# Reordering of the work around the hand-over from batch 0 to batch 1 in the fp32 adaLN block kernel

A Trainium2 kernel in Tile, reviewed for correctness before it was run.

## The reference

~~~python
import numpy as np
import jax
import jax.numpy as jnp
def _softmax(x, axis=-1):
    return jax.nn.softmax(x, axis=axis)
def _gelu(x):
    return jax.nn.gelu(x, approximate=True)
def _silu(x):
    return jax.nn.silu(x)
def _sigmoid(x):
    return jax.nn.sigmoid(x)
def _layernorm(x, axis=-1, eps=1e-05):
    m = jnp.mean(x, axis=axis, keepdims=True)
    v = jnp.var(x, axis=axis, keepdims=True)
    return (x - m) / jnp.sqrt(v + eps)
def _scatter_add(tgt, idx, src, axis=0):
    return tgt.at[idx].add(src)
def _segment_sum(src, seg, n):
    return jax.ops.segment_sum(src, seg, n)
kernel_name = 'mk_adaln_d1_jaxref_r4_e0b12a'
def setup_inputs(seed: int=0):
    np.random.seed(seed)
    _w = jnp.asarray
    def _L0_attn_setup():
        import jax, jax.numpy as jnp
        import numpy as np
        key = jax.random.key(seed)
        k1, k2, k3 = jax.random.split(key, 3)
        N, S, D = (8, 512, 256)
        x = jax.random.normal(k1, (N, S, D), dtype=jnp.float32)
        std = np.sqrt(2.0 / D).astype(np.float32)
        w_lhs = jax.random.normal(k2, (1, 1, D), dtype=jnp.float32) * std
        w_rhs = jax.random.normal(k3, (1, 1, D), dtype=jnp.float32) * std
        return {'x': x, 'w_lhs': w_lhs, 'w_rhs': w_rhs}
    _L0_attn_in = _L0_attn_setup()
    def _L0_ffn_setup():
        import jax, jax.numpy as jnp
        import numpy as np
        HIDDEN = 256
        INTER = 1024
        key = jax.random.key(seed)
        k1, k2, k3, k4, k5 = jax.random.split(key, 5)
        hidden_states = jax.random.normal(k1, (4, 512, HIDDEN), dtype=jnp.float32)
        W1 = jax.random.normal(k2, (HIDDEN, INTER), dtype=jnp.float32) * (1.0 / np.sqrt(HIDDEN))
        b1 = jax.random.normal(k3, (INTER,), dtype=jnp.float32) * 0.02
        W2 = jax.random.normal(k4, (INTER, HIDDEN), dtype=jnp.float32) * (1.0 / np.sqrt(INTER))
        b2 = jax.random.normal(k5, (HIDDEN,), dtype=jnp.float32) * 0.02
        return {'hidden_states': hidden_states, 'W1': W1, 'b1': b1, 'W2': W2, 'b2': b2}
    _L0_ffn_in = _L0_ffn_setup()
    _L0_c = _w((lambda *s: np.random.randn(*s).astype(np.float32) * 0.05)(8, 256))
    _L0_wmod = _w((lambda *s: np.random.randn(*s).astype(np.float32) * 0.05)(256, 6 * 256) * 256 ** (-0.5))
    _d = {'L0_attn_x': _L0_attn_in['x'], 'L0_attn_w_lhs': _L0_attn_in['w_lhs'], 'L0_attn_w_rhs': _L0_attn_in['w_rhs'], 'L0_ffn_W1': _L0_ffn_in['W1'], 'L0_ffn_b1': _L0_ffn_in['b1'], 'L0_ffn_W2': _L0_ffn_in['W2'], 'L0_ffn_b2': _L0_ffn_in['b2'], 'L0_c': _L0_c, 'L0_wmod': _L0_wmod}
    _x0 = _d['L0_attn_x']
    _d['L0_attn_x'] = jax.random.normal(jax.random.fold_in(jax.random.key(seed), 1), (8, 1024, 256), dtype=_x0.dtype)
    del _x0
    return _d
def reference(L0_attn_x, L0_attn_w_lhs, L0_attn_w_rhs, L0_ffn_W1, L0_ffn_b1, L0_ffn_W2, L0_ffn_b2, L0_c, L0_wmod):
    def _L0_attn_ref(x, w_lhs, w_rhs):
        import jax, jax.numpy as jnp
        import numpy as np
        lhs = x * w_lhs
        rhs = x * w_rhs
        scores = jnp.einsum('nsd,ntd->nst', lhs, rhs)
        attn = jax.nn.softmax(scores, axis=2)
        return jnp.einsum('nst,ntd->nsd', attn, x)
    def _L0_ffn_ref(hidden_states, W1, b1, W2, b2):
        import jax, jax.numpy as jnp
        import numpy as np
        HIDDEN = 256
        INTER = 1024
        h = jax.nn.relu(jnp.einsum('bsh,hi->bsi', hidden_states, W1) + b1)
        return jnp.einsum('bsi,ih->bsh', h, W2) + b2
    x = L0_attn_x
    mod = (_silu(L0_c) @ L0_wmod).reshape(L0_c.shape[0], 6, 1, -1)
    sa, ca, ga, sb, cb, gb = (mod[:, 0], mod[:, 1], mod[:, 2], mod[:, 3], mod[:, 4], mod[:, 5])
    ga = (2 * (ga >= 0) - 1) * jnp.maximum(jnp.abs(ga), 0.25)
    gb = (2 * (gb >= 0) - 1) * jnp.maximum(jnp.abs(gb), 0.25)
    h = _layernorm(x, axis=-1) * (1 + ca) + sa
    x = x + ga * _L0_attn_ref(h, L0_attn_w_lhs, L0_attn_w_rhs)
    h = _layernorm(x, axis=-1) * (1 + cb) + sb
    x = x + gb * _L0_ffn_ref(h, L0_ffn_W1, L0_ffn_b1, L0_ffn_W2, L0_ffn_b2)
    return x
_drawn_inputs = setup_inputs
def setup_inputs(seed=0):
    import zlib
    import numpy as np
    out = dict(_drawn_inputs(seed))
    spreads = {}
    factors = {'L0_attn_w_lhs': 8.0, 'L0_attn_w_rhs': 8.0, 'L0_ffn_b1': 8.0, 'L0_ffn_b2': 8.0}
    for name, (base, spread) in spreads.items():
        noise = np.random.default_rng([zlib.crc32(name.encode()), seed]).standard_normal(out[name].shape)
        drawn = base * np.exp(spread * noise) if base else spread * noise
        out[name] = jnp.asarray(drawn.astype(out[name].dtype))
    for name, factor in factors.items():
        out[name] = (out[name] * factor).astype(out[name].dtype)
    return out
~~~

## The kernel before

This version passed the check below.

Parts that the change does not touch are left out, as marked.

~~~python
from collections import deque
from contextlib import ExitStack
import concourse.bass as bass
import concourse.tile as tile
from concourse import mybir
from concourse.bass import ds, ts
from concourse.masks import make_identity
from concourse._compat import with_exitstack
from concourse.hw_specs import get_activation_tables
F32 = mybir.dt.float32
AF = mybir.ActivationFunctionType
ALU = mybir.AluOpType
AX = mybir.AxisListType
PSUM = bass.MemoryType.PSUM
P = 128
EPS = 1e-5
GATE_MIN = 0.25
TABLE = list(get_activation_tables("trn2")).index("natural_log_exp_and_others")
@with_exitstack
def adaln_block_kernel(
    ctx: ExitStack,
    tc: tile.TileContext,
# ... lines 23 to 32 left out
):
    nc = tc.nc
    B, S, D = x.shape
    INTER = W1.shape[1]
    NT = S // P
    ND = D // P
    NI = INTER // P
    HALF = 512
    TH = HALF // P
    H2 = HALF // 2
    NH = NI // 2
    V = 32
    NV = P // V
    DX = D + 4
    const = ctx.enter_context(tc.tile_pool(name="const", bufs=1))
    two = ctx.enter_context(tc.tile_pool(name="two", bufs=2))
    work = ctx.enter_context(tc.tile_pool(name="work", bufs=3))
    ps_s = ctx.enter_context(tc.tile_pool(name="ps_s", bufs=2, space=PSUM))
    ps_t = ctx.enter_context(tc.tile_pool(name="ps_t", bufs=2, space=PSUM))
    ps_a = ctx.enter_context(tc.tile_pool(name="ps_a", bufs=4, space=PSUM))
    dram = ctx.enter_context(tc.tile_pool(name="dram", bufs=1, space=bass.MemoryType.DRAM))
    last = {}
    def pin(first):
        for ins in nc.cur_bb.bb.instructions[first:]:
            before = last.get(ins.engine)
            if before is not None:
                tc.add_manual_dep(
# ... lines 60 to 69 left out
    def load_x(b, g, queue=nc.scalar):
        x_t[b, g] = two.tile([P, TH, D], F32, tag="x", name=f"x_{b}_{g}", bufs=6)
# ... lines 72 to 76 left out
    early_d = two.tile([P, 4, D], F32, tag="X", name="early_d", bufs=1)
# ... lines 78 to 80 left out
    for g in range(2):
        x_t[0, g] = two.tile([P, TH, D], F32, tag="x", name=f"x_0_{g}", bufs=6)
# ... lines 83 to 87 left out
    wm = two.tile([P, ND, 6 * D], F32, tag="f", name="wm", bufs=1)
# ... lines 89 to 99 left out
    w1 = const.tile([P, ND, INTER], F32, name="w1")
    w2 = const.tile([P, NI, D], F32, name="w2")
# ... lines 102 to 105 left out
    early_a = two.tile([P, 2, HALF], F32, tag="Y", name="early_a", bufs=1)
    early_b = two.tile([P, 8, D], F32, tag="ft", name="early_b", bufs=1)
    zeros, sign = early_a[:, 0], early_a[:B, 1].rearrange("b (j d) -> b j d", d=D)
    nc.vector.memset(zeros, 0.0)
    early_c = two.tile([P, 4, D], F32, tag="hT", name="early_c", bufs=1)
    rows_sb = early_c[:B]
    ident = const.tile([P, P], F32, name="ident")
    make_identity(nc, ident)
    eps = const.tile([P, 1], F32, name="eps")
    nc.gpsimd.memset(eps, EPS)
    nc.gpsimd.memset(early_c, 0.0)
    def warm(n):
        pw = ps_s.tile([P, HALF], F32, tag="s", name=f"pw_{n}")
# ... lines 119 to 127 left out
    pt_c = ps_t.tile([P, HALF], F32, tag="t", name="pt_c")
    NC_ = ND * B
    for k in range(ND):
        nc.tensor.transpose(pt_c[:, ts(k, B)], c_sb[:, ts(k, P)], ident[:B, :B])
    scT = const.tile([P, ND, B], F32, name="scT")
    scf = scT.rearrange("p k b -> p (k b)")
    den = const.tile([P, NC_], F32, name="den")
# ... lines 135 to 141 left out
    cols = const.tile([P, NI + 2 * ND], F32, name="cols")
    def columns(src, at):
        n = src.shape[0]
        pv = ps_t.tile([P, HALF], F32, tag="t", name=f"pt_v{at}")
# ... lines 146 to 152 left out
    def mod_rows(part, parts):
        pm = ps_a.tile([P, HALF], F32, tag="a", name=f"pmr_{part}")
# ... lines 155 to 166 left out
    def mod_columns(part):
        pc = ps_a.tile([P, HALF], F32, tag="a", name=f"pmc_{part}")
# ... lines 169 to 174 left out
    sides = const.tile([P, 2, 2, ND, B], F32, name="sides")
# ... lines 176 to 184 left out
    def rows_tile(b):
        rows_t[b] = two.tile([P, 2, D], F32, tag="rows", name=f"rows_{b}")
# ... lines 187 to 189 left out
    def stats(mv, t, src, name):
        st = work.tile([P, nc.vector.BN_STATS_DIM], F32, tag="st", name=f"st_{name}")
        nc.vector.bn_stats(st, src)
        nc.vector.bn_aggr(mv[:, t, :], st)
    def rstd_of(mv, tag, name):
        r = work.tile([P, TH], F32, tag=tag, name=name)
# ... lines 196 to 200 left out
    def prepare_start(b):
        xg_t[b] = two.tile([P, NT, DX], F32, tag="xg", name=f"xg_{b}")
        nc.gpsimd.memset(xg_t[b][:, :, D : D + 1], 1.0)
    def prepare_stats(b, g, tiles=range(TH)):
        if tiles[0] == 0:
            mv = work.tile([P, TH, 2], F32, tag="mva", name=f"mva_{b}_{g}")
# ... lines 207 to 212 left out
    def prepare_norm(b, g, tiles=range(TH)):
        mv, r = pre[b, g]
        if b > 0:
            shift = work.tile([P, TH], F32, tag="rs", name=f"rs_{b}_{g}")
# ... lines 217 to 234 left out
    def move(out, blocks, m, name, hurry=True):
        D_ = dram.tile([NV, V, NV, NT * V], F32, tag="D", name=f"D_{name}", bufs=3)
        D_ = D_[:, :, :, 0:m]
# ... lines 238 to 247 left out
    def turn_blocks(src, name, X=None):
        T = two.tile([P, NV, NT * V], F32, tag="T", name=f"T_{name}", bufs=3)
# ... lines 250 to 254 left out
        if X is None:
            X = two.tile([P, NV, NT * V], F32, tag="X", name=f"X_{name}", bufs=1)
# ... lines 257 to 262 left out
    def prepare_turn_apart(b, g, side):
        tag = "lr"[side] + "T"
        T = two.tile([P, ND, HALF], F32, tag=tag, name=f"{tag}_{b}_{g}", bufs=2)
# ... lines 266 to 272 left out
    def prepare_turn(b, g, vector=True):
        xg, pts = xg_t[b], []
        lT = lT_t[b, g] = two.tile([P, ND, HALF], F32, tag="lT", name=f"lT_{b}_{g}", bufs=2)
        rT = rT_t[b, g] = two.tile([P, ND, HALF], F32, tag="rT", name=f"rT_{b}_{g}", bufs=2)
        rows = lambda T, k: T[:, k, :].rearrange("p (t a v) -> p t a v", a=NV, v=V)
        for k in range(ND):
            if b > 0:
                pt = pre[b, g][:, k]
            else:
                pt = ps_t.tile([P, HALF], F32, tag="t", name=f"pth_{b}_{g}_{k}")
# ... lines 283 to 313 left out
    def direct(b, i, parts=range(S // HALF)):
        if i == 0 and parts[0] == 0:
            sc_t[b] = two.tile([P, NT, NV, NT, V], F32, tag="sc", name=f"sc_{b}", bufs=1)
        for n in parts:
# ... lines 318 to 320 left out
            psc = ps_s.tile([P, HALF], F32, tag="s", name=f"psc_{b}_{i}_{n}")
# ... lines 322 to 333 left out
    def mirror(b, i):
# ... lines 335 to 340 left out
        T = two.tile([P, NV, NT * V], F32, tag="T", name=f"Tm_{b}_{i}", bufs=3)
        T = T.rearrange("p b m -> p (b m)")[:, : NV * n * V].rearrange(
# ... lines 343 to 352 left out
    def mirror_first(i):
        sc = first_scores()
        j = i + 1
        while j < NT:
            n = min(TH, NT - j)
            pool, tag = (ps_t, "t") if j == i + 1 else (ps_a, "a")
            pt = pool.tile([P, HALF], F32, tag=tag, name=f"ptm_{i}_{j}")
# ... lines 360 to 367 left out
    def row_max(b, i):
        m = work.tile([P, 1], F32, tag="m", name=f"m_{b}_{i}")
        nc.vector.tensor_reduce(m, score_row(b, i), AX.XY, ALU.max)
        max_t[b, i] = m
    def max_turn(b, i):
        pm = ps_t.tile([P, HALF], F32, tag="t", name=f"pm_{b}_{i}")
        nc.tensor.transpose(pm[:, :P], max_t.pop((b, i)).to_broadcast([P, P]), ident)
        pT_t[b, i] = pm
    def subtract(b, i):
        pm = pT_t.pop((b, i))
        pT = work.tile([P, NT, P], F32, tag="pT", name=f"pT_{b}_{i}")
# ... lines 379 to 388 left out
    def mvb_of(b, g):
        if (b, g) not in mvb_t:
            mvb_t[b, g] = work.tile([P, TH, 2], F32, tag="mvb", name=f"mvb_{b}_{g}")
        return mvb_t[b, g]
    def product(b, i, parts=(0, 1)):
        pT = pT_t[b, i]
        if 0 in parts:
            po_t[b, i] = ps_a.tile([P, HALF], F32, tag="a", name=f"po_{b}_{i}")
# ... lines 397 to 407 left out
    def product_out(b, i):
        po = po_t.pop((b, i))
        g, j = divmod(i, TH)
        rl = work.tile([P, 1], F32, tag="rl", name=f"rl_{b}_{i}")
# ... lines 412 to 415 left out
    XS = D - P + 1
    tsum = const.tile([P, 4, TH, P + 4], F32, name="tsum")
# ... lines 418 to 428 left out
    def pair_begin(b, i, between=None):
        W = work.tile([P, 2, D + 4], F32, tag="W", name=f"W_{b}_{i}", bufs=1)
        pp = ps_a.tile([P, HALF], F32, tag="a", name=f"pp_{b}_{i}")
# ... lines 432 to 435 left out
        ):
            for t in range(TH):
# ... lines 438 to 440 left out
                )
            if between and h == 0:
                between()
        nc.scalar.copy(W[:, 1, rows], pp[:, 0:XS])
# ... lines 445 to 449 left out
    def left_sum(b, i):
        s1 = two_t["s1"] = work.tile([P, TH, P], F32, tag="s1", name=f"s1_{b}_{i}", bufs=1)
# ... lines 452 to 461 left out
    def pair_end(b, i):
        (s2, s4), (s3, a22) = halves(pT_t.pop((b, i))), halves(pT_t.pop((b, i + 1)))
        s1 = two_t.pop("s1")
        pq = ps_a.tile([P, HALF], F32, tag="a", name=f"pq_{b}_{i}")
        pr = ps_a.tile([P, HALF], F32, tag="a", name=f"pr_{b}_{i}")
# ... lines 467 to 479 left out
    def pair_out(b, i):
# ... lines 481 to 491 left out
        rl = work.tile([P, 2], F32, tag="rl2", name=f"rl_{b}_{i}", bufs=1)
# ... lines 493 to 497 left out
        ):
# ... lines 499 to 501 left out
            )
    def pair_stats(b, i):
        two_t.pop((b, i))
        for t in (i, i + 1):
# ... lines 506 to 511 left out
    def later(out, in0, row, op):
        queue.append(lambda: nc.gpsimd.tensor_tensor(out, in0, row, op))
    def ffn_rstd(b, g):
        mv = mvb_t.pop((b, g))
        ffn["r", g] = mv, rstd_of(mv, "rb", f"rb_{b}_{g}")
    def ffn_norm(b, g):
        mv, r = ffn.pop(("r", g))
        X = two.tile([P, NV, NT * V], F32, tag="X", name=f"X_f{b}_{g}", bufs=1)
        xn = X.rearrange("p a m -> p (a m)").rearrange("p (j d) -> p j d", d=D)
        if b + g > 0:
            shift = work.tile([P, TH], F32, tag="rs", name=f"rs_f{b}_{g}")
# ... lines 523 to 548 left out
    def ffn_turn(b, g):
        hT = two.tile([P, ND, HALF], F32, tag="hT", name=f"hT_{b}_{g}", bufs=1)
        split = lambda T: T.rearrange("p (t a v) -> p t a v", a=NV, v=V)
        if (b, g) == (0, 0):
            xn, X = ffn.pop(("xn", g))[0], []
            for k in range(ND):
                pt = ps_t.tile([P, HALF], F32, tag="t", name=f"ptx_{b}_{g}_{k}")
# ... lines 556 to 558 left out
        else:
            X = ffn.pop(("X", g))
            X = [X[:, k] for k in range(ND)]
# ... lines 562 to 569 left out
        hs = two.tile([P, 3, H2], F32, tag="hs", name=f"hs_{b}_{g}", bufs=1)
# ... lines 571 to 582 left out
    def pair_products(b, g, c, between=None):
        if c == 0:
            ffn["f"] = two.tile([P, NI, HALF], F32, tag="f", name=f"f_{b}_{g}", bufs=1)
            if b < B - 1:
                ffn["ft"] = two.tile([P, 3, NH, H2], F32, tag="ft", name=f"ft_{b}_{g}", bufs=1)
# ... lines 588 to 591 left out
        pa = ps_a.tile([P, HALF], F32, tag="a", name=f"pa_{b}_{g}_{c}")
        pb = pool.tile([P, HALF], F32, tag=tag, name=f"pb_{b}_{g}_{c}")
        pc = ps_a.tile([P, HALF], F32, tag="a", name=f"pc_{b}_{g}_{c}")
        mm(pa[:, lo], w1[:, 0, n], hT[:, 0, lo])
        mm(pa[:, hi], s1, hs[:, 0])
        tag, bufs = ("s1", 1) if b == B - 1 and c % 3 == 2 else ("kept", 2)
        kept = work.tile([P, HALF], F32, tag=tag, name=f"kept_{b}_{g}_{c}", bufs=bufs)
        nc.scalar.copy(kept, pa)
# ... lines 600 to 606 left out
    def pair_sums(b, g, c):
        pa, pb, pc, kept = pairs[c]
        f = ffn["f"]
        u = work.tile([P, H2], F32, tag="u", name=f"u_{b}_{g}_{c}", bufs=2)
# ... lines 611 to 649 left out
    def y_first(b, g, between=None):
        Y = ffn["Y"] = two.tile([P, 2, HALF], F32, tag="Y", name=f"Y_{b}_{g}", bufs=1)
        f, ft = ffn["f"], ffn["ft"]
        ya = ps_a.tile([P, HALF], F32, tag="a", name=f"ya_{b}_{g}")
        yb = ps_a.tile([P, HALF], F32, tag="a", name=f"yb_{b}_{g}")
# ... lines 655 to 668 left out
    def y_second(b, g, between=None):
        f, ft = ffn["f"], ffn["ft"]
        yc = ps_a.tile([P, HALF], F32, tag="a", name=f"yc_{b}_{g}")
        yd = ps_a.tile([P, HALF], F32, tag="a", name=f"yd_{b}_{g}")
# ... lines 673 to 685 left out
    def y_gate(b):
        Y = ffn["Y"]
# ... lines 688 to 692 left out
    def y_turn(b, g, hurry=False):
        Y = ffn["Y"]
        T = two.tile([P, NV, NT * V], F32, tag="T", name=f"T_y{b}_{g}", bufs=3)
# ... lines 696 to 700 left out
        Y = Y.rearrange("p h r -> p (h r)").rearrange("p (b m) -> p b m", b=NV)
# ... lines 702 to 712 left out
    def load_last():
        last_ = two.tile([P, NT, NV, NT, V], F32, tag="sc", name="w2g", bufs=1)
# ... lines 715 to 727 left out
    def second(b, a, parts=(0, 1)):
        w2g, f = ffn["w2g"], ffn["f"]
        if 0 in parts:
            out_t[a] = ps_a.tile([P, HALF], F32, tag="a", name=f"py_{b}_{a}")
# ... lines 732 to 739 left out
                stop=(i == order[-1]),
            )
    def second_out(b, a):
        q = a % 2
        if a == 0:
            O = two.tile([P, 3, NH, H2], F32, tag="ft", name="o", bufs=1)
            out_t["o"] = O.rearrange("p j c r -> p (j c r)").rearrange("p (a d) -> p a d", d=D)
        o = out_t["o"][:, a - q : a - q + 2]
        nc.vector.tensor_tensor(o[:, q, :], out_t.pop(a)[:, :D], x_tile(b, a), ALU.add)
        if a >= NT - 2:
            nc.sync.dma_start(out=out[b, ts(a, P), :], in_=o[:, q, :])
        elif q == 1:
            nc.sync.dma_start(
                out=out[b, ds((a - 1) * P, 2 * P), :].rearrange("(q p) d -> p q d", p=P),
                in_=o,
            )
    prepare_start(0)
    prepare_stats(0, 0, range(2))
    silu()
    prepare_stats(0, 0, range(2, TH))
    prepare_rstd(0, 0)
    mod_rows(0, 2)
    columns(wv, NI)
    prepare_stats(0, 1, range(2))
    prepare_norm(0, 0)
    prepare_stats(0, 1, range(2, TH))
    make_sides()
    prepare_rstd(0, 1)
    prepare_norm(0, 1, range(TH // 2, TH))
    prepare_turn(0, 0)
    prepare_norm(0, 1, range(TH // 2))
    w1s = const.tile([P, 3, INTER // 2], F32, name="w1s")
    w2s = const.tile([P, 3, NH, P], F32, name="w2s")
    b1_step = const.tile([P, NH], F32, name="b1_step")
    def sum_weights():
        add = nc.gpsimd.tensor_tensor
        LO, HI = slice(0, INTER // 2), slice(INTER // 2, INTER)
        add(w1s[:, 1], w1[:, 0, LO], w1[:, 0, HI], ALU.subtract)
        add(w1[:, 0, HI], w1[:, 0, HI], w1[:, 1, HI], ALU.add)
        add(w1s[:, 0], w1[:, 0, HI], w1[:, 0, LO], ALU.subtract)
        add(w1s[:, 2], w1[:, 1, LO], w1s[:, 0], ALU.subtract)
        a11, a12 = w2[:, 0:NH, 0:P], w2[:, NH:NI, 0:P]
        a21, a22 = w2[:, 0:NH, P:D], w2[:, NH:NI, P:D]
        add(w2s[:, 0], a21, a22, ALU.add)
        add(w2s[:, 1], w2s[:, 0], a11, ALU.subtract)
        add(w2s[:, 2], a12, w2s[:, 1], ALU.subtract)
        add(a21, a11, a21, ALU.subtract)
    mod_rows(2, 1)
    mod_rows(5, 1)
    direct(0, 0, range(1))
    left = prepare_turn(0, 1, vector=False)
    direct(0, 1, range(1))
    raw = mod[:, 2:6:3, :]
    nc.vector.tensor_scalar(sign, raw, 0.0, 2.0, ALU.is_ge, ALU.mult)
    nc.vector.scalar_tensor_tensor(gate, raw, -1.0, raw, ALU.mult, ALU.max)
    nc.vector.tensor_scalar(gate, gate, GATE_MIN, None, ALU.max)
    nc.vector.scalar_tensor_tensor(gate, sign, -1.0, gate, ALU.add, ALU.mult)
    nc.vector.scalar_tensor_tensor(
        rows_sb[:, 0, :], mod[:, 1, :], 1.0, gate[:, 0, :], ALU.add, ALU.mult
    )
    nc.vector.tensor_tensor(rows_sb[:, 1, :], mod[:, 0, :], gate[:, 0, :], ALU.mult)
    nc.vector.tensor_copy(rows_sb[:, 2, :], gate[:, 1, :])
    nc.vector.tensor_tensor(rows_sb[:, 3, :], gate[:, 1, :], b2_row, ALU.mult)
    for k in range(ND):
        left(k)
    rows_tile(0)
    rows_d = dram.tile([B, 4, D], F32, name="rows_d")
    nc.sync.dma_start(out=rows_d, in_=rows_sb)
    load_rows(1, nc.sync)
    def first_rows():
        pr = ps_a.tile([P, HALF], F32, tag="a", name="prow")
        nc.tensor.matmul(
            pr[:, :HALF],
            lhsT=ident[:, 0:1].to_broadcast([P, P]),
            rhs=early_c[:, 0:2, :].rearrange("b j d -> b (j d)"),
            start=True,
            stop=True,
        )
        return pr
    def keep_rows(pr, j):
        nc.scalar.copy(rows_t[0][:, j, :], pr[:, ts(j, D)])
    gcol = const.tile([P, 2, ND, B], F32, name="gcol")
    def make_gcol():
        pg = ps_a.tile([P, HALF], F32, tag="a", name="pt_g")
        for j in range(2):
            for k in range(ND):
                nc.tensor.transpose(
                    pg[:, ts(j * ND + k, B)], rows_sb[:, 2 + j, ts(k, P)], ident[:B, :B]
                )
        nc.scalar.copy(gcol.rearrange("p j k b -> p (j k b)"), pg[:, : 2 * ND * B])
    direct(0, 0, range(1, 2))
    pr = first_rows()
    keep_rows(pr, 0)
    direct(0, 1, range(1, 2))
    xg_half = lambda g: nc.vector.tensor_tensor(
        xg_t[0][:, ts(g, TH), 0:D],
        xg_t[0][:, ts(g, TH), 0:D],
        rows_t[0][:, 0:1, :].to_broadcast([P, TH, D]),
        ALU.mult,
    )
    row_max(0, 0)
    xg_half(0)
    mirror(0, 0)
    xg_half(1)
    keep_rows(pr, 1)
    direct(0, 2)
    max_turn(0, 0)
    row_max(0, 1)
    for g in range(2):
        x_plus(0, g)
    subtract(0, 0)
    mirror(0, 1)
    exponent(0, 0)
    mod_rows(3, 2)
    max_turn(0, 1)
    subtract(0, 1)
    while queue:
        spare()
    sum_weights()
    modT = const.tile([P, 2, ND, B], F32, name="modT")
    def make_columns():
        make_gcol()
        columns(b1_rows, 0)
        nc.gpsimd.tensor_tensor(b1_step, cols[:, NH:NI], cols[:, 0:NH], ALU.subtract)
        pmb = mod_columns(3)
        nc.vector.tensor_copy(modT[:, 0], pmb[:, 0])
        nc.vector.tensor_scalar(modT[:, 1], pmb[:, 1], 1.0, None, ALU.add)
    def early(b, i):
        if b == 0:
            if i in (1, 2):
                prepare_rstd(1, i - 1)
            elif i == 5:
                ffn_rstd(0, 0)
            if i in (1, 2):
                prepare_norm(1, i - 1)
                x_plus(1, i - 1)
            if i in (3, 4):
                xg_times(1, i - 3)
            elif i == 5:
                prepare_turn(1, 0)
            elif i == 6:
                load_x(2, 0)
        else:
            if i == 2 and b + 1 < B:
                prepare_norm(b + 1, 0)
            elif i == 6 and b + 2 < B:
                load_x(b + 2, 0)
    def turns(b, i):
        if b == 0 and i == 2:
            Y = two.tile([P, 2, HALF], F32, tag="Y", name="Y_early", bufs=1)
            Y = Y.rearrange("p h r -> p (h r)").rearrange("p (b m) -> p b m", b=NV)
            prepare_blocks(1, 0, Y)
        elif b == 0 and i == 3:
            prepare_blocks(1, 1)
        if b > 0 and i == 2:
            ffn_turn(b - 1, 1)
        if i == (7 if b < B - 1 else 6):
            ffn_turn(b, 0)
    def middle(b, i):
        if i == 0:
            ffn_norm(b - 1, 1)
        elif i == (6 if b < B - 1 else 5):
            ffn_norm(b, 0)
    def norms(b, i):
        if b > 0 and i == 0:
            ffn_blocks(b - 1, 1)
        if b == 0:
            if i == 0:
                prepare_start(1)
        elif b + 1 < B:
            if i == 1:
                prepare_start(b + 1)
                prepare_stats(b + 1, 0)
            elif i == 2:
                prepare_blocks(b + 1, 0)
                x_plus(b + 1, 0)
                xg_times(b + 1, 0)
        elif i == 5:
            ffn_blocks(b, 0)
        if b == B - 1:
            return
        if i == 6:
            if b == 0:
                ffn_norm(b, 0)
            ffn_blocks(b, 0)
    def weights(b, i):
        subtract(b, i)
        exponent(b, i)
    last_exponent = (0, 1)
    late = None
    for b in range(B):
        for i in range(NT):
            assert i > 0 or not queue
            ahead = (b, i + 2) if i + 2 < NT else (b + 1, i + 2 - NT)
            if ahead[0] == B:
                ahead = None
            fb, fg = b - 1, i // TH
            first = b > 0 and i % TH < 2
            c = i % TH * 2
            if (b, i) == (0, NT - 2):
                prepare_turn(1, 1)
                pair_begin(b, i)
                exponent(*last_exponent)
                direct(*ahead)
                pair_begin_sum(b, i)
                norms(b, i)
                mirror(*ahead)
                early(b, i)
                for _ in range(4):
                    spare()
                right_sums(b, range(4))
                left_sums(b, i)
                row_max(*ahead)
                late, last_exponent = ahead, None
                continue
            if ahead and ahead != (0, 2):
                direct(*ahead)
            if b == 0:
                if ahead[0] == 0:
                    row_max(*ahead)
                else:
                    mirror(*ahead)
                turns(b, i)
                if i == NT - 1:
                    pair_end(b, i - 1)
                    pair_out(b, i - 1)
                    pair_stats(b, i - 1)
                    spare()
                    assert not queue
                    right_sums(1, range(4))
                    continue
                product(b, i, (0,))
                spare()
                if i in (0, 1):
                    prepare_stats(1, i)
                if ahead[0] == 0:
                    mirror(*ahead)
                if last_exponent:
                    exponent(*last_exponent)
                last_exponent = ahead if ahead[0] == 0 else None
                early(b, i)
                spare()
                product(b, i, (1,))
                if ahead[0] == 0:
                    max_turn(*ahead)
                product_out(b, i)
                spare()
                if ahead[0] == 0:
                    subtract(*ahead)
                if i == 0:
                    make_columns()
                norms(b, i)
                spare()
                continue
            turn_max = (lambda: max_turn(*late)) if late else (lambda: None)
            extra = (1, 1) if (b, i) == (1, 0) else None
            if extra:
                row_max(*extra)
            if first:
                ub, ug = (b - 1, 0) if i >= TH else (b - 2, 1)
                back = i % TH == 0 and ub >= 0
                pair_products(fb, fg, c, turn_max)
                if i == 0:
                    ffn_rstd(b - 1, 1)
                if i == 4:
                    y_gate(fb)
                    if b + 1 < B:
                        prepare_rstd(b + 1, 1)
                if i == TH + 1:
                    pair_relu(c - 1)
                pair_sums(fb, fg, c)
                if (b, i) == (1, 0):
                    subtract(*late)
                if i == 4:
                    y_turn(fb, 0)
                if ahead:
                    mirror(*ahead)
                pair_last(fb, fg, c)
                if i == 0 and back:
                    for q in range(2):
                        y_add(ub, ug, q)
                if i == TH + 1:
                    pair_turn(c - 1)
                if late and i != 4 and (b, i) != (1, 0):
                    subtract(*late)
                pair_products(fb, fg, c + 1, (lambda: max_turn(*extra)) if extra else None)
                if (b, i) == (1, 0):
                    exponent(*late)
                    late = None
                if (b, i) == (B - 1, 5):
                    ffn_rstd(b, 0)
                if i == 5:
                    exponent(*late)
                    if b + 1 < B:
                        prepare_turn_apart(b + 1, 1, 1)
                        prepare_turn_apart(b + 1, 1, 0)
                if i == 1:
                    exponent(*late)
                    left_sum(b, i)
                elif i == 4 and b + 1 < B:
                    prepare_norm(b + 1, 1)
                    x_plus(b + 1, 1)
                pair_relu(c)
                sides_too = i == 4 and b + 1 < B
                if sides_too:
                    prepare_turn_apart(b + 1, 0, 1)
                if late and i == 0:
                    exponent(*late)
                if sides_too:
                    prepare_turn_apart(b + 1, 0, 0)
                middle(b, i)
                pair_sums(fb, fg, c + 1)
                pair_last(fb, fg, c + 1)
                if i == 4:
                    if b + 1 < B:
                        prepare_blocks(b + 1, 1)
                        xg_times(b + 1, 1)
                    weights(*late)
                if ahead and ahead != extra:
                    row_max(*ahead)
                pair_turn(c)
                if i == 0:
                    pair_relu(c + 1)
                    pair_turn(c + 1)
                if i == 4:
                    for q in range(2):
                        y_add(ub, ug, q)
                if c > 0:
                    pair_relu(c + 1)
                    pair_turn(c + 1)
            else:
                half = i % TH - 2
                if i == NT - 2:
                    for q in (1, 3):
                        if (b, q) in two_t:
                            pair_stats(b, q)
                if i == 2:
                    left_sums(b, 1)
                elif i == 3:
                    pair_begin(b, i, turn_max)
                elif i == 6:
                    pair_begin(b, i, lambda: (max_turn(*late), weights(*late)))
                elif not ahead:
                    pair_end(b, i - 1)
                    pair_out(b, i - 1)
                    pair_stats(b, i - 1)
                if half:
                    y_second(fb, fg, turn_max if i == NT - 1 else None)
                else:
                    y_first(fb, fg, turn_max if i == 2 else None)
                if ahead:
                    mirror(*ahead)
                if i == 2 and b + 1 < B:
                    prepare_rstd(b + 1, 0)
                elif i == 6 and b + 1 < B:
                    ffn_rstd(b, 0)
                elif i == NT - 1 and b == B - 1:
                    ffn_rstd(b, 1)
                if i in (3, 6):
                    pair_begin_sum(b, i)
                if i == 2:
                    weights(*late)
                elif i == 6:
                    left_sums(b, i)
                spare()
                early(b, i)
                if late and half:
                    weights(*late)
                middle(b, i)
                if i == 2 and b + 1 < B:
                    load_x(b + 1, 1)
                spare()
                if ahead:
                    row_max(*ahead)
                if half:
                    y_second_sums(fb)
                    if i == NT - 1:
                        y_gate(fb)
                    elif b + 1 < B:
                        prepare_stats(b + 1, 1)
                else:
                    y_first_sums()
                spare()
            if extra:
                subtract(*extra)
            if i == NT - 1 and 0 < b < B - 1:
                y_turn(fb, fg, True)
            turns(b, i)
            norms(b, i)
            if extra:
                exponent(*extra)
            if not first:
                for _ in range(4 if half else 1):
                    spare()
            if i in (0, 5):
                product(b, i)
                product_out(b, i)
            elif i == 1:
                pair_begin(b, i)
                pair_begin_sum(b, i)
            elif i == 3:
                left_sums(b, i)
            elif i in (2, 4) or i == NT - 1 and ahead:
                pair_end(b, i - 1)
                pair_out(b, i - 1)
                if i == NT - 1:
                    assert not queue
                    right_sums(b + 1, range(4))
                if i == NT - 1 or b == B - 1:
                    pair_stats(b, i - 1)
            late = ahead if ahead != extra else None
            if first and back:
                y_out(ub, ug)
            if i == 0 and b + 1 < B:
                load_rows(b + 1)
            if (b, i) == (B - 1, 5):
                load_last()
                ffn_bias(b, 0)
    b = B - 1
    for g in range(NT // TH):
        for c in range(NH):
            pair_products(b, g, c)
            if g == 0 and c == 0:
                ffn_norm(b, 1)
                ffn_bias(b, 1)
            spare()
            spare()
            if c > 1:
                pair_relu(c - 2)
            if c > 0:
                pair_last(b, g, c - 1)
            pair_sums(b, g, c)
            if g == 0 and c == 1:
                ffn_blocks(b, 1)
            elif g == 0 and c == 2:
                y_turn(b - 1, 1)
        pair_relu(NH - 2)
        pair_last(b, g, NH - 1)
        pair_relu(NH - 1)
        if g == 0:
            y_add(b - 1, 1, 0)
            y_add(b - 1, 1, 1)
            y_out(b - 1, 1)
            ffn_turn(b, 1)
        tiles = range(g * TH, (g + 1) * TH)
        for a in tiles[:3]:
            second(b, a, (0,))
        for a in tiles:
            second(b, a, (0, 1) if a == tiles[3] else (1,))
            second_out(b, a)
            spare()
            spare()
    pin(pin_from)
_INS = [
    "L0_attn_x",
    "L0_attn_w_lhs",
    "L0_attn_w_rhs",
    "L0_ffn_W1",
    "L0_ffn_b1",
    "L0_ffn_W2",
    "L0_ffn_b2",
    "L0_c",
    "L0_wmod",
]
def kernel(**inputs):
    import numpy as _np
    import concourse.bacc as _bacc
    import concourse.tile as _tile
    from concourse import mybir as _mybir
    from concourse.bass_utils import run_bass_kernel_spmd as _run
    nc = _bacc.Bacc("TRN2", target_bir_lowering=False, num_devices=1)
    arrays, args = {}, []
    for name in _INS:
        a = _np.ascontiguousarray(inputs[name])
        arrays[f"in_{name}_dram"] = a
        args.append(
            nc.dram_tensor(
                f"in_{name}_dram", a.shape, _mybir.dt.from_np(a.dtype), kind="ExternalInput"
            ).ap()
        )
    shape = tuple(inputs["L0_attn_x"].shape)
    args.append(nc.dram_tensor("out_0_dram", shape, F32, kind="ExternalOutput").ap())
    with _tile.TileContext(nc) as tc:
        adaln_block_kernel(tc, *args)
    r = _run(nc, [arrays], core_ids=[0])
    return r.results[0]["out_0_dram"]
~~~

## The change

The change retunes the pinned instruction order for the last two query tiles of batch 0 and the first step of batch 1. The feed-forward normalisation of batch 0's first half is issued at the head of step (0, 6), and the two score halves of batch 1's first row are placed on either side of the pending exponent. The statistics of the last tile pair move into step (1, 0), where the vector and scalar engines should have room, and the rstd that needs them is issued later in that step. The arithmetic is meant to stay the same; only idle time should shrink.

~~~diff
--- before.py
+++ after.py
@@ -936,14 +936,15 @@
             fb, fg = b - 1, i // TH
             first = b > 0 and i % TH < 2
             c = i % TH * 2
             if (b, i) == (0, NT - 2):
+                norms(b, i)
                 prepare_turn(1, 1)
                 pair_begin(b, i)
+                direct(*ahead, (0,))
                 exponent(*last_exponent)
-                direct(*ahead)
+                direct(*ahead, (1,))
                 pair_begin_sum(b, i)
-                norms(b, i)
                 mirror(*ahead)
                 early(b, i)
                 for _ in range(4):
                     spare()
@@ -962,9 +963,8 @@
                 turns(b, i)
                 if i == NT - 1:
                     pair_end(b, i - 1)
                     pair_out(b, i - 1)
-                    pair_stats(b, i - 1)
                     spare()
                     assert not queue
                     right_sums(1, range(4))
                     continue
@@ -998,9 +998,9 @@
             if first:
                 ub, ug = (b - 1, 0) if i >= TH else (b - 2, 1)
                 back = i % TH == 0 and ub >= 0
                 pair_products(fb, fg, c, turn_max)
-                if i == 0:
+                if i == 0 and b > 1:
                     ffn_rstd(b - 1, 1)
                 if i == 4:
                     y_gate(fb)
                     if b + 1 < B:
@@ -1025,8 +1025,10 @@
                 pair_products(fb, fg, c + 1, (lambda: max_turn(*extra)) if extra else None)
                 if (b, i) == (1, 0):
                     exponent(*late)
                     late = None
+                    pair_stats(0, 6)
+                    ffn_rstd(0, 1)
                 if (b, i) == (B - 1, 5):
                     ffn_rstd(b, 0)
                 if i == 5:
                     exponent(*late)
~~~

## The check

The check is the build for the chip, then a run in the instruction-level simulator with its race detector on. The run must end, and the outputs must be finite and agree with the reference within bounds. The ways it can end:

A. it passes
B. a data race: two accesses to the same memory (SBUF, PSUM or DRAM) that nothing orders, a PSUM bank conflict among them
C. a semaphore race: a wait that different increments can meet, or an increment or clear that is not ordered with a wait and can change what the wait sees
D. deadlock or hang: instructions wait on each other for ever, whether the build finds the cycle, the simulator stops, or the run times out
E. NaN or inf turns up in an output or on the way
F. wrong values: finite, but they differ from the reference by more than the check allows
G. a read of memory that was never written or still holds another tile's data, or an access out of bounds
H. the build refuses the kernel: no space, an operand or instruction that the hardware rules do not allow, or a check of the builder such as low-precision accumulation
I. the chip stops the program with an error

## The review, before the run

**Order model.** `pin(pin_from)` chains instructions of one engine in emission order through `last.get(ins.engine)`. Moving a call therefore moves it in each engine's real order, and Tile cannot repair the order within one engine. A tile's slot frees only after all accessors of the earlier tile, including accessors emitted later.

**Tag "X" (bufs=1), the riskiest buffer.**
- `turns(0, 3)` calls `prepare_blocks(1, 1)` without a buffer, so `turn_blocks` takes `tag="X" ... bufs=1`. For batch 1's first half the author passes `Y_early` instead, so that both halves can be alive.
- The second half is consumed only in `prepare_turn(1, 1)`, through `pt = pre[b, g][:, k]`, at step (0, 6).
- `norms(0, 6)` runs `ffn_norm(0, 0)`, which takes `X_f0_0` from the same single slot and writes `xn` into it.
- Before the change, `prepare_turn(1, 1)` came first, so the readers were already emitted when `X_f0_0` needed the slot. Now the first write of `X_f0_0` is emitted ahead of those readers, with one slot for two live tiles.
- If both sit on one engine, the write waits for the release, the release waits for the reads, and the reads are pinned behind the write. That is a cycle the build should find.

**Which engines.** The bodies are partly left out.
- `ffn_norm` makes `shift` only for `b + g > 0`, the form a scalar activation needs. The (0, 0) case has no shift, which suggests subtract-then-multiply with `tensor_scalar` on VectorE or GpSimd.
- `prepare_turn` has `vector=True` by default. Its batch 0 input is PSUM, which GpSimd cannot read, so its sides are probably split between VectorE and ScalarE.
- VectorE is the likelier home of `ffn_norm(0, 0)`. An fp32 SBUF-to-SBUF `tensor_scalar` runs at twice the base rate there, according to the Trainium skill's "VectorE: DVE Perf Modes".
- If it runs on GpSimd, the result is only a stall.

Elsewhere X is kept strictly in order. `prepare_turn_apart(b + 1, 1, ...)` at i = 5 precedes `ffn_norm(b, 0)` at i = 6, and `ffn_turn(b - 1, 1)` at i = 2 precedes `prepare_blocks(b + 1, 0)`.

**Tag "sc" (bufs=1).** `direct(1, 0, (0,))` allocates `sc_1`. The last visible reader of `sc_0` is `subtract(0, 7)`, emitted at step (0, 5). `exponent(0, 7)` should work on `pT`, so it does not hold `sc_0`. `parts=(1,)` skips the allocation, as it should. Safe.

**PSUM.** Two `psc` tiles in `ps_s` (bufs=2) are used as before. The split leaves the PE order unchanged and only interleaves the exponent with the evacuations. Safe.

**lT/rT (bufs=2).** `lT_1_1` reuses the slot of `lT_0_1`, whose last use is `direct(0, 7)` at step (0, 5). Safe.

**Statistics.**
- `pair_stats(0, 6)` now runs at (1, 0), after `pair_out(0, 6)`. `ffn_rstd(0, 1)` follows it, and `middle(1, 0)` calls `ffn_norm(0, 1)` later still.
- The guard `i == 0 and b > 1` prevents a second pop of `mvb_t`.
- Batch 0's second-half x tiles are not changed in between; `ffn_blocks(0, 1)` comes in `norms(1, 0)`, afterwards.
- The `two_t` key (0, 6) stays until it is popped, and no visible lookup collides with it.

**Queue asserts.** `norms` preceded the four `spare()` calls of (0, 6) before and still does, so the queue should still be empty at (0, 7).

**Numerics, races, shapes.** Same operations on the same operands. Tile derives its waits from the accesses. No new shape or dtype.

**Least trust.** `norms(b, i)` placed in front of `prepare_turn(1, 1)`, because of the single X slot.

A 0.33, B 0.01, C 0.01, D 0.60, E 0.01, F 0.01, G 0.01, H 0.02, I 0.00

Forecast: D.

## The result

The version deadlocked.

~~~text
DeadlockException: Deadlock detected!
Tile X_f0_0_624 (needed by I-625, InstTensorScalarPtr from kernel.py::531) is waiting for a slot of tag 'X' of pool 'two' (bufs=1); all of that tag's slots are held by X_a1_1_519.
If the tiles on a line above must be live at the same time, raise bufs= for their tag or give some of them another tag.
  line 1224, in kernel: with _tile.TileContext(nc) as tc:
~~~

## The repair

A later version passed the same check. Against the failing version:

~~~diff
--- before.py
+++ after.py
@@ -931,20 +931,20 @@
         for i in range(NT):
             assert i > 0 or not queue
             ahead = (b, i + 2) if i + 2 < NT else (b + 1, i + 2 - NT)
             if ahead[0] == B:
                 ahead = None
             fb, fg = b - 1, i // TH
             first = b > 0 and i % TH < 2
             c = i % TH * 2
             if (b, i) == (0, NT - 2):
+                prepare_turn(1, 1)
                 norms(b, i)
-                prepare_turn(1, 1)
                 pair_begin(b, i)
                 direct(*ahead, (0,))
                 exponent(*last_exponent)
                 direct(*ahead, (1,))
                 pair_begin_sum(b, i)
                 mirror(*ahead)
                 early(b, i)
                 for _ in range(4):
                     spare()
~~~

## Why

**The two tiles.** Tag "X" of pool `two` has one slot.
- The holder is `X_a1_1_519`. By its name it belongs to batch 1, half 1. The only call for that pair is `prepare_blocks(1, 1)` in `turns(0, 3)`. It passes no buffer, unlike `prepare_blocks(1, 0, Y)`, so `turn_blocks` takes `tag="X"` with `bufs=1`.
- The waiter is `X_f0_0_624`. `ffn_norm` names its tile `name=f"X_f{b}_{g}"`, and `ffn_norm(0, 0)` is called only from `norms(0, 6)`.
- The waiting instruction is an `InstTensorScalarPtr` from `kernel.py::531`. That line falls in the stretch left out after the head of `ffn_norm` (lines 523 to 548).

**Code order in the failing version.**
1. At step (0, 3), `X_a1_1` is written and takes the slot.
2. At step (0, 6), `norms(b, i)` now comes first. It emits the instruction that first needs `X_f0_0`.
3. Right after it, `prepare_turn(1, 1)` emits reads of `X_a1_1` through `pt = pre[b, g][:, k]`, for k = 0 and 1.

A slot is released only after every accessor of its tile, whether emitted before or after the request. So the write in step 2 waits for the reads in step 3. `pin` adds a manual dependency from the previous instruction on the same engine, using `last.get(ins.engine)`. A read pinned behind the waiting write, or behind something that depends on it, cannot run first. The write waits for the release, the release for the reads, and the reads for the write. The build reports this as one tile waiting and one tile holding all slots.

In the passing version before the change, `prepare_turn(1, 1)` opened the step and `norms(b, i)` came after `pair_begin_sum(b, i)`. The reads were therefore emitted ahead of the write, and one slot was enough.

**The repair.** It swaps two lines, so that `prepare_turn(1, 1)` precedes `norms(b, i)` again. Every read of `X_a1_1` in that step is then ahead of the first write of `X_f0_0`, and the release can happen. This removes the cycle itself and does not merely quiet a check. The version passed the same check.

**What has nothing to do with it.** The repair keeps all of the following, and passes:
- `direct(*ahead, (0,))` and `direct(*ahead, (1,))` around `exponent(*last_exponent)`;
- `pair_stats` removed from (0, 7);
- the guard `if i == 0 and b > 1:`;
- `pair_stats(0, 6)` and `ffn_rstd(0, 1)` in step (1, 0).

It also keeps `norms(b, i)` ahead of `pair_begin(b, i)`. Moving the normalisation earlier was harmless in itself; only its place against `prepare_turn(1, 1)` mattered.

**Not settled.** The message does not name the engine of the waiting instruction, and the bodies of `prepare_blocks`, `ffn_norm`, `prepare_turn` and part of `pin` are wholly or partly left out. That `pre[1, 1]` holds `X_a1_1` is inferred from the names, the visible use in `prepare_turn` and the message. Whether a read shares that engine directly, or sits behind another instruction of `norms(0, 6)` that depends on the write, is not shown. The tool also offers `bufs=` or another tag. A second X slot would cost NV × NT × V × 4 bytes = 4 × 8 × 32 × 4 = 4 KiB per partition. Whether that fits and passes is not run.

## On a chip

The build stops while it allocates slots, so no program from this version reaches a chip. If the write went ahead without waiting for the slot, it could overwrite `X_a1_1` before `prepare_turn(1, 1)` reads it and so give wrong values. That rests on the code order and is not run.

## The review in hindsight

The review forecast D and named the cause. The deciding step was to follow tag "X" across steps: `turns(0, 3)` fills its only slot, `prepare_turn(1, 1)` drains it, and the moved `norms(b, i)` asks for it in between. The tool names exactly these two tiles. The guess that the (0, 0) normalisation uses `tensor_scalar` also fits the reported `InstTensorScalarPtr`.

One step is weaker than it reads: "If it runs on GpSimd, the result is only a stall." This assumes that only the engine of the first write matters. `norms(0, 6)` goes on to `ffn_blocks(b, 0)` and the rest of `ffn_norm`. Any of their instructions that depends on that write, pinned on a reader's engine ahead of `prepare_turn(1, 1)`, would close the cycle just as well. The visible order of calls in `norms` was enough to keep that case open. The engine is still not shown, so the third of the chance left on A rested partly on an unclosed alternative.

## What to carry to other kernels

When a call moves in a kernel whose per-engine order is pinned, list for each bufs=1 tag the step that fills the slot, every access of that tile and the next first write. No access of that tile may be pinned behind the next first write, or behind something that depends on it; such an order can deadlock the build. Look for the request in helper functions, since here the new tile was two calls below the moved line. Restoring the order of read and request was enough in this case, with the rest of the move kept.
